# A change to a kernel

A Trainium2 kernel in raw Bass. Each change is traced through the code before it is run; then its result is given, and at the end why.

## The inputs

From the reference program:

~~~python
kernel_name = 'mk_decoder_preln_d1_seqx_r4_b2ba00'
~~~

The reference program's inputs, by name, type and shape:

~~~text
x: float32 [8, 256, 512]
ctx_2048: float32 [8, 256, 512]
mask_Bx1x2048_fk1: float32 [8, 1, 512]
L0_attn_Wq: float32 [2048, 512]
L0_attn_Wk: float32 [2048, 512]
L0_attn_Wv: float32 [2048, 512]
L0_attn_Wg: float32 [2048, 512]
L0_attn_Wo: float32 [512, 2048]
L0_attn_Ws1: float32 [16, 512]
L0_attn_Ws2: float32 [1024, 16]
L0_attn_bs2: float32 [1024]
L0_attn_g_norm_weight: float32 [128]
L0_xattn_Wq: float32 [256, 256]
L0_xattn_bq: float32 [256]
L0_xattn_Wk: float32 [256, 256]
L0_xattn_bk: float32 [256]
L0_xattn_Wv: float32 [256, 256]
L0_xattn_bv: float32 [256]
L0_ffn_weight1: bfloat16 [1408, 512]
L0_ffn_weight2: bfloat16 [1408, 512]
L0_ffn_weight3: bfloat16 [512, 1408]
~~~

## The kernel

This version passes the check below. Parts that the changes do not touch are left out, as marked.

~~~python
from contextlib import ExitStack
import numpy as np
import concourse.bass as bass
from concourse import mybir
F32 = mybir.dt.float32
F32R = mybir.dt.float32r
BF16 = mybir.dt.bfloat16
ALU = mybir.AluOpType
ACT = mybir.ActivationFunctionType
AX_X = mybir.AxisListType.X
B, T, D = 8, 256, 512
N_TOK = B * T
H, DK, M = 16, 128, 64
RANK = 16
P = 128
C = D // P
GROUPS = H // 2
HALVES = 2
HT = N_TOK // HALVES
UT = 512
UNITS = HT // UT
# ... lines 22 to 28 left out
BLK = 64
SBLK = 64
NBLK = FF * D // BLK
BPP = NBLK // P
NSB = NBLK // SBLK
SBP = NSB // 2
XH, XD = 16, 16
# ... lines 36 to 45 stand in the diff
def to_bf16(a):
# ... lines 47 to 49 left out
def code_book():
    levels = to_bf16(np.array(NF4, np.float32))
    bits = np.arange(0, 0x3F81, dtype=np.uint32)
    pos = (bits << 16).view(np.float32)
    grid = np.concatenate([-pos[::-1], pos[1:]])
    dist = to_bf16(np.abs(grid[:, None] - levels[None, :]).astype(np.float32))
    idx = np.argmin(dist, axis=1)
    assert (np.diff(idx) >= 0).all()
    return levels, [float(grid[idx <= i].max()) for i in range(15)]
def after(eng, sem, value):
    if not (isinstance(value, int) and value <= 0):
        eng.wait_ge(sem, value)
class Scope(ExitStack):
# ... lines 63 to 66 left out
    def sb(self, name, shape, dt=F32):
        return self.enter_context(self.nc.sbuf_tensor(f"{self.tag}_{name}", shape, dt))
    def banks(self, name, n=1):
        return self.enter_context(self.nc.psum_tensor(f"{self.tag}_{name}", [P, n, 512], F32))
    def sems(self, names):
        self.used = [self.enter_context(self.nc.semaphore(f"{self.tag}_{n}")) for n in names.split()]
        return self.used
def clear(nc, semaphores):
    with nc.Block() as block:
        @block.gpsimd
# ... lines 77 to 83 stand in the diff
        xh = sb("xh", [P, C, HT], F32R)
# ... lines 85 to 104 left out
        ident = sb("ident", [P, P])
# ... lines 106 to 116 left out
        qvT = sb("qvT", [P, UT])
# ... lines 118 to 123 stand in the diff
        pok = banks("pok")
        po = banks("po", 2)
        (const_in, x_loaded, ws2_in, qk_in, vg_in, wo_in, qk_split, vg_split, wo_split, qk_hi, vg_hi, wo_hi, wo_scaled,
         stats_done, var_eps, rstd_done, xn_done, xn_trans, xh_done, xl_done,
         ws1_hi, ws1_done, s1_ready, s1_copied, filled,
         s_ready, clipped, es_done, cum_ready, enz_done,
         qk_ready, roped_m, q_read, roped, vg_ready, v_done, g_tanh, gs_done,
# ... lines 131 to 137 stand in the diff
            "s_ready clipped es_done cum_ready enz_done "
            "qk_ready roped_m q_read roped vg_ready v_done g_tanh gs_done "
# ... lines 140 to 146 stand in the diff
            return not isinstance(n, int) or n >= k
# ... lines 148 to 158 left out
        def _(sp):
# ... lines 160 to 167 left out
            def load_weights(g):
                after(sp, s_ready, UNITS * g)
                for r in (0, 32):
                    sp.dma_start(ws2x[r:r + RANK, :], ws2[bass.ds(g, 1)].rearrange("g r n -> r (g n)")).then_inc(ws2_in, 16)
                    sp.dma_start(ws2x[r + RANK:r + RANK + 1, :], bs2[bass.ds(g, 1), :]).then_inc(ws2_in, 16)
                after(sp, qk_split, g)
# ... lines 174 to 188 stand in the diff
            nc.scalar.activation(ws1_h[:], ws1r[:], ACT.Copy).then_inc(ws1_hi, 1)
            for i in range(HTILES):
                act.wait_ge(xn_trans, i + 1)
                nc.scalar.activation(xh[:, :, i * P:(i + 1) * P],
                                     pj[:, i % 2, :].rearrange("p (c t) -> p c t", c=C), ACT.Copy).then_inc(xh_done, 1)
# ... lines 194 to 348 left out
        def _(dve):
# ... lines 350 to 431 left out
            def og_low(m):
                for h in range(2):
                    dve.wait_ge(ogh_done, 2 * m + h + 1)
                    nc.vector.tensor_tensor(ogl[:, h, :], po[:, h, :], ogh[:, h, :].bitcast(F32),
                                            ALU.subtract).then_inc(ogl_done, 1)
            def add_out(m, pm):
                for tt in range(4):
# ... lines 439 to 447 stand in the diff
                rotate(n, 0)
                inverse_sums(n, p)
                if began(n, 2):
                    og_low(n - 2)
# ... lines 452 to 472 stand in the diff
                og_low(m - 1)
# ... lines 474 to 483 left out
        def _(pe):
# ... lines 485 to 656 left out
            def core(m, pm):
# ... lines 658 to 668 left out
                out_transposes(m, pm)
# ... lines 670 to 713 stand in the diff
        K = [sb(f"K{i}", [P, XH // 2, 512], F32R) for i in range(3)]
        xt = sb("xt", [P, 3, 2, 512])
        cx = sb("cx", [P, 2, 512])
        mb = sb("mb", [P, 3, 512])
# ... lines 718 to 723 left out
        ident = sb("ident", [P, P])
        hi, lo = sb("hi", [P, 4, 512], F32R), sb("lo", [P, 4, 512], F32R)
# ... lines 726 to 739 stand in the diff
        mq, mk = Q[1][0:B], K[1][0:B]
        pp, pm, pd, pa = banks("pp", 2), banks("pm", 2), banks("pd", 2), banks("pa", 2)
# ... lines 742 to 763 stand in the diff
            step(6, 0, 2, False, True)
            step(7, 1, 2, False, False)
        FREE = 17
        block = s.enter_context(nc.Block())
        @block.sync
        def _(sp):
            sp.sem_inc(x2_stored, FREE)
            sp.dma_start(m8[:], mask_all).then_inc(m_in, 16)
# ... lines 772 to 781 stand in the diff
            sp.wait_ge(rows_out, 32)
            def load(b, r):
                if not isinstance(b, int):
                    sp.wait_ge(x2_stored, FREE + 32 * b - 64)
                sp.dma_start(xt[:, r], x1_in[bass.ds(b, 1)].rearrange("b t p d -> p (b t) d")).then_inc(x_in, 16)
                after(sp, vb_done, 2 * b)
# ... lines 788 to 796 stand in the diff
                for e in range(2):
                    sp.dma_start(Q[r][64 * e + 48:64 * e + 53].bitcast(F32), rows_dram[bass.ds(b, 1), 0:5, :].rearrange("b r (o t) -> (b r) o t", o=1)
                                 .to_broadcast([5, XH // 2, 512])).then_inc(stack_in[r], 16)
                    sp.dma_start(K[r][64 * e + 48:64 * e + 54].bitcast(F32), rows_dram[bass.ds(b, 1), 5:11, :].rearrange("b r (o t) -> (b r) o t", o=1)
                                 .to_broadcast([6, XH // 2, 512])).then_inc(stack_in[r], 16)
                sp.wait_ge(split_out, 32 * b + 32)
                for w, tile, order in ((0, Q[r], (0, 0, 1)), (1, K[r], (0, 1, 0))):
                    for seg, part in enumerate(order):
                        for e in range(2):
                            for ot in range(2):
                                src = split_dram[part, :, 2 * w + ot, :].rearrange("(j e r) t -> e r j t", j=4, e=2)[e]
                                sp.dma_start(tile[64 * e + 16 * seg:64 * e + 16 * seg + 16, 4 * ot:4 * ot + 4, :].bitcast(F32),
                                             src).then_inc(stack_in[r], 16)
            def rows(b, r):
                sp.wait_ge(maxT_done, b + 1)
                sp.dma_start(max_dram, mT[:].bitcast(F32)).then_inc(max_out, 16)
                sp.wait_ge(max_out, 16 * b + 16)
# ... lines 814 to 895 stand in the diff
            def values(b, r, j):
                pool.wait_ge(vb_done, 2 * b + j + 1)
                for k in range(2):
                    col = mc[:, bass.ds(b, 1), 2 * j + k:2 * j + k + 1].rearrange("p b q -> p (b q)").to_broadcast([P, 256])
                    last = nc.gpsimd.tensor_tensor(vx[:, r, 2 * j + k, :], vb[:, k, :], col, ALU.mult)
# ... lines 901 to 949 stand in the diff
# ... lines 950 to 957 left out
            nc.vector.tensor_scalar(mk[:, 0:2, :], mq[:, 0:2, :].bitcast(F32), 0.0, -4.0 * NEG_ROOT, ALU.mult, ALU.add).then_inc(rows_b, 1)
            for row, src in ((2, 0), (3, 1), (4, 0)):
                last = nc.vector.tensor_scalar(mk[:, row, :], mq[:, src, :].bitcast(F32), -4.0, None, ALU.mult)
# ... lines 961 to 968 stand in the diff
                for ct in range(2):
                    nc.vector.bn_stats(stats[:, ct, :], xt[:, r, ct, :]).then_inc(stat, 1)
# ... lines 971 to 984 left out
            def take_projection(b, r, j):
                if j < 4:
# ... lines 987 to 993 stand in the diff
# ... lines 994 to 1001 left out
            def row_max(b, h, q):
                n = 64 * b + 4 * h + q
                dve.wait_ge(max_ready, n + 1)
                if h == 0 and q == 0:
                    after(dve, maxT_ready, b)
                nc.vector.reduce_max(mx[:, h % 2, h // 2, q:q + 1], pm[:, q % 2, :], AX_X).then_inc(max_done, 1)
            def max_rows(b):
# ... lines 1009 to 1061 stand in the diff
                        take_projection(b + 2, (r + 2) % 3, h)
                    if what == "max":
                        row_max(b + 1, h, q)
                    if what == "rows":
                        max_rows(b + 1)
                    if what == "stats":
# ... lines 1068 to 1077 stand in the diff
            pe.sem_inc(dot_ready, FREE)
# ... lines 1079 to 1085 stand in the diff
                    after(pe, vb_done, 2 * b)
                elif j < 2:
# ... lines 1088 to 1093 left out
                if j < 4:
                    w, src = ((wq_t, xn), (wk_t, cx))[j // 2]
# ... lines 1096 to 1105 left out
            def row_scores(b, r, k, h, q):
                n = 64 * b + 4 * h + q
                if h == 0 and q == 0:
                    pe.wait_ge(stack_in[r], 16 * 28 * k + 16 * 28)
                if h == 0 and q < 2:
                    after(pe, maxT_done, b)
                else:
                    pe.wait_ge(max_done, n - 1)
                e, hp = h % 2, h // 2
                z = slice(64 * e, 64 * e + STACK_K - 1)
                mm(pm[:, q % 2, :], Q[r][z, hp, q * P:(q + 1) * P], K[r][z, hp, :], start=True, stop=True).then_inc(max_ready, 1)
            def transpose_max(b):
                pe.wait_ge(max_done, 64 * b + 64)
                nc.tensor.transpose(pm[:, 0, 0:P], mx[:].rearrange("p e h q -> p (e h q)"), ident[:]).then_inc(maxT_ready, 1)
            def dot(b, r, h, q):
# ... lines 1121 to 1123 left out
                if h == 0 and q < 2:
                    pe.wait_ge(exp_done, FREE + 64 * b)
                else:
                    pe.wait_ge(exp_done, FREE + n - 1)
# ... lines 1128 to 1155 stand in the diff
                        row_scores(b + 1, (r + 1) % 3, k + (r + 1) // 3, h, q)
                    if what == "rows":
# ... lines 1158 to 1160 left out
def nf4_scales(nc, w_in, ones_in, flat_dram, deq_dram, inv_out):
    with Scope(nc, "n") as s:
        sb = s.sb
        w = sb("w", [P, 3, NFLAT], BF16)
        ones = sb("ones", [P, P])
        scaler, inv = sb("scaler", [P, 3, BPP]), sb("inv", [P, 3, BPP])
        part, mean = sb("part", [P, 3]), sb("mean", [P, 3], BF16)
# ... lines 1168 to 1174 left out
        deq = sb("deq", [SBP, 3, 2, SBLK], BF16)
# ... lines 1176 to 1236 left out
        sb, banks = s.sb, s.banks
# ... lines 1238 to 1240 left out
        identb, ident = sb("identb", [P, P], BF16), sb("ident", [P, P])
        xt, xr, xn = sb("xt", [P, 4, D]), sb("xr", [P, 4, D]), sb("xn", [P, 2, D])
# ... lines 1243 to 1247 left out
        pa, pb, po, pt = banks("pa", 2), banks("pb", 2), banks("po", 2), banks("pt", 2)
# ... lines 1249 to 1316 left out
            def high(g, tt):
                act.wait_ge(t_ready, 4 * g + tt + 1)
                nc.scalar.activation(xh[:, :, tt * P:(tt + 1) * P], pt[:, tt % 2, :].rearrange("p (c t) -> p c t", c=C),
                                     ACT.Copy).then_inc(xh_done, 1)
# ... lines 1321 to 1367 left out
            def low(g, tt):
                dve.wait_ge(xh_done, 4 * g + tt + 1)
                V.tensor_tensor(xl[:, :, tt * P:(tt + 1) * P], pt[:, tt % 2, :].rearrange("p (c t) -> p c t", c=C),
                                xh[:, :, tt * P:(tt + 1) * P].bitcast(F32), ALU.subtract).then_inc(xl_done, 1)
# ... lines 1372 to 1468 left out
def decoder(nc, a, out):
    x1 = nc.dram_tensor("x1_scratch", [B, 2, P, D], F32).ap()
    x2 = nc.dram_tensor("x2_scratch", [B, 2, P, D], F32).ap()
    parts = nc.dram_tensor("parts_scratch", [2, P, 4, 512], F32).ap()
    rows = nc.dram_tensor("rows_scratch", [B, 11, 512], F32).ap()
    maxima = nc.dram_tensor("maxima_scratch", [64, P], F32).ap()
    scalers = nc.dram_tensor("scalers_scratch", [3, NBLK], F32).ap()
# ... lines 1476 to 1488 stand in the diff
    c = np.ascontiguousarray
    def heads(w):
        return w.reshape(GROUPS, 2, P, C, P).transpose(0, 4, 3, 1, 2)
    pos = np.arange(T, dtype=np.float32)
# ... lines 1493 to 1495 left out
    tables = np.stack([np.concatenate([cos, cos]), np.concatenate([-sin, sin])], axis=1).astype(np.float32)
# ... lines 1497 to 1534 left out
~~~

## The check

Each version is built for the chip and then run in the instruction-level simulator with its race detector on. The run must end, and the outputs must be finite and agree with the reference within bounds. A version can fail by a data race, a semaphore race, a deadlock, NaN or inf, wrong values, a read of memory that it has not written, or a refusal by the build. The simulator fills memory that was never written with NaN and refuses most reads of bytes that still belong to an earlier tile. The race detector takes semaphore waits and drains, with what follows from them, as order. Queue order serves between TensorE's matmuls and transposes, except in the row-tile case below; on another engine it does not order a compute instruction's write after an earlier compute instruction's read, whatever the distance. It also counts as data races, when nothing orders them, two engines on one PSUM bank and 32-partition quadrant, reads included; two matmuls from different row tiles of one tiling mode into one bank and quadrant; and two Pool instructions in which different Q7 cores both read or both write the same 16 partitions, the cores being counted from each operand's start partition. A wait on an engine's compute instruction covers its earlier compute instructions. Most reads of SBUF or PSUM bytes last written under another tensor's name are refused, padding included.

## Change 1, to the kernel above

~~~diff
--- before.py
+++ after.py
@@ -36,10 +36,11 @@
 SC = 4
 PARTS = 8
 PART = NFLAT // PARTS
-CHUNKS = 3 * PARTS // B
+CHUNKS = 3 * PARTS // HALVES
 NF4_OPS = 31
-LAG = 2
-GROUPS4 = 4
+LAG = 4
+RING = 6
+PAIRS = XH // 2
 STACK_K = 54
 NF4 = (-1.0, -0.6962, -0.5251, -0.3949, -0.2844, -0.1848, -0.0911, 0.0,
        0.0796, 0.1609, 0.2461, 0.3379, 0.4407, 0.5626, 0.723, 1.0)
@@ -77,7 +78,34 @@
         def _(pool):
             for sem in semaphores:
                 pool.sem_clear(sem)
-def self_attention(nc, half, x_in, wqk, wvg, wo, gnorm, ws1, ws2, bs2, tables, masks, ident_in, x1_out):
+def nf4_operation(nc, j, k, w, neg, pos, lev, inv, deq, levels, edges):
+    V = nc.vector
+    def by_block(tile):
+        return tile.rearrange("p (b n) -> p b n", n=BLK)
+    def of_part(scales):
+        cols = scales[:, bass.ds(PART // BLK * k, PART // BLK)]
+        return cols.rearrange("p (b o) -> p b o", o=1).to_broadcast([P, PART // BLK, BLK])
+    if j == 0:
+        return V.tensor_tensor(by_block(w), by_block(w), of_part(inv), ALU.mult)
+    if j == 1:
+        return V.tensor_scalar(neg, w, edges[6], float(levels[6]), ALU.is_le, ALU.mult)
+    if j == 2:
+        return V.tensor_scalar(pos, w, edges[7], float(levels[8]), ALU.is_gt, ALU.mult)
+    if j < 15:
+        n = (j - 3) // 2 + 1
+        if j % 2:
+            return V.tensor_scalar(lev[:, n % 2], w, edges[6 - n], float(levels[6 - n]), ALU.is_le, ALU.mult)
+        return V.tensor_tensor(neg, neg, lev[:, n % 2], ALU.min)
+    if j < 29:
+        n = (j - 15) // 2 + 1
+        if j % 2:
+            return V.tensor_scalar(lev[:, n % 2], w, edges[7 + n], float(levels[8 + n]), ALU.is_gt, ALU.mult)
+        return V.tensor_tensor(pos, pos, lev[:, n % 2], ALU.max)
+    if j == 29:
+        return V.tensor_tensor(neg, neg, pos, ALU.add)
+    return V.tensor_tensor(by_block(w), by_block(neg), of_part(deq), ALU.mult)
+def self_attention(nc, half, x_in, wqk, wvg, wo, gnorm, ws1, ws2, bs2, tables, masks, ident_in, x1_out,
+                   nf4_in, inv_in, deq_in, nf4_out):
     with Scope(nc, f"a{half}") as s:
         sb, banks = s.sb, s.banks
         acc = sb("acc", [P, HTILES, D])
@@ -118,6 +146,11 @@
         sq = sb("sq", [P, 2, 512])
         ms, ors = sb("ms", [P, 8]), sb("ors", [P, 8])
         ogh, ogl = sb("ogh", [P, 2, UT], F32R), sb("ogl", [P, 2, UT], F32R)
+        wt = sb("wt", [P, UNITS, PART], BF16)
+        neg, pos = sb("neg", [P, PART], BF16), sb("pos", [P, PART], BF16)
+        lev = sb("lev", [P, 2, PART], BF16)
+        inv, deq = sb("inv", [P, 3 * BPP]), sb("deq", [P, 3 * BPP], BF16)
+        levels, edges = code_book()
         pj = banks("pj", 2)
         ps = banks("ps")
         paw = banks("paw", 2)
@@ -131,7 +164,8 @@
          a_ready, a_masked, ok_ready, ok_scaled, ok_max, ok_sub, prob_exp, prob_sum, prob_inv,
          prob_enz, qve_done, qvT_ready, qvT_done, esT_ready, esT_done,
          w2_ready, w2_masked, o_ready, squared, ms_sum, ms_eps, ors_done, og_mul, og_done,
-         ogT_ready, ogh_done, ogl_done, y_ready, added, out_done) = s.sems(
+         ogT_ready, ogh_done, ogl_done, y_ready, added, out_done,
+         scales_in, wt_0, wt_1, nf4_step, nf4_stored) = s.sems(
             "const_in x_loaded ws2_in qk_in vg_in wo_in qk_split vg_split wo_split qk_hi vg_hi wo_hi wo_scaled "
             "stats_done var_eps rstd_done xn_done xn_trans xh_done xl_done "
             "ws1_hi ws1_done s1_ready s1_copied filled "
@@ -140,7 +174,9 @@
             "a_ready a_masked ok_ready ok_scaled ok_max ok_sub prob_exp prob_sum prob_inv "
             "prob_enz qve_done qvT_ready qvT_done esT_ready esT_done "
             "w2_ready w2_masked o_ready squared ms_sum ms_eps ors_done og_mul og_done "
-            "ogT_ready ogh_done ogl_done y_ready added out_done")
+            "ogT_ready ogh_done ogl_done y_ready added out_done "
+            "scales_in wt_0 wt_1 nf4_step nf4_stored")
+        part_in = (wt_0, wt_1)
         N_CONST = 16 * 6
         LAST = UNITS * GROUPS - 1
         def began(n, k):
@@ -174,15 +210,42 @@
                 sp.dma_start(qk_raw[:], wqk[bass.ds(g, 1)].rearrange("g p c n -> p (g c) n")).then_inc(qk_in, 16)
                 after(sp, vg_split, g)
                 sp.dma_start(vg_raw[:], wvg[bass.ds(g, 1)].rearrange("g p c n -> p (g c) n")).then_inc(vg_in, 16)
+            def load_out(g):
                 after(sp, wo_split, g)
                 sp.dma_start(wo_raw[:], wo[bass.ds(g, 1)].rearrange("g p c n -> p (g c) n")).then_inc(wo_in, 16)
+            def part(k, c, more):
+                k_all = CHUNKS * half + k
+                sp.wait_ge(nf4_step, NF4_OPS * k + NF4_OPS)
+                sp.dma_start(nf4_out[bass.ds(k_all, 1)].rearrange("k p n -> (k p) n"), wt[:, c]).then_inc(nf4_stored, 16)
+                if more:
+                    sp.wait_ge(nf4_stored, 16 * k + 16)
+                    sp.dma_start(wt[:, c], nf4_in[bass.ds(k_all + UNITS, 1)].rearrange("k p n -> (k p) n")).then_inc(part_in[c], 16)
             load_weights(0)
-            with sp.Fori(1, GROUPS) as g:
+            load_out(0)
+            sp.dma_start(inv[:], inv_in).then_inc(scales_in, 16)
+            sp.dma_start(deq[:].rearrange("p (i b) -> p i b", i=3), deq_in.rearrange("i (p b) -> p i b", p=P)).then_inc(scales_in, 16)
+            for c in range(UNITS):
+                sp.dma_start(wt[:, c], nf4_in[CHUNKS * half + c]).then_inc(part_in[c], 16)
+            load_weights(1)
+            load_out(1)
+            load_weights(2)
+            part(0, 0, True)
+            load_out(2)
+            with sp.Fori(3, GROUPS - 1) as g:
                 load_weights(g)
+                part(2 * g - 5, 1, True)
+                part(2 * g - 4, 0, True)
+                load_out(g)
+            load_weights(GROUPS - 1)
+            part(CHUNKS - 3, 1, True)
+            part(CHUNKS - 2, 0, False)
+            load_out(GROUPS - 1)
+            part(CHUNKS - 1, 1, False)
             for tt in range(HTILES):
                 sp.wait_ge(added, 4 * (UNITS * (GROUPS - 1) + tt // 4) + tt % 4 + 1)
                 sp.dma_start(x1_out[half, :, tt, :], acc[:, tt, :]).then_inc(out_done, 16)
             sp.wait_ge(out_done, 16 * HTILES)
+            sp.wait_ge(nf4_stored, 16 * CHUNKS)
         @block.scalar
         def _(act):
             act.wait_ge(const_in, N_CONST)
@@ -439,9 +502,21 @@
                     dve.wait_ge(y_ready, 4 * m + tt + 1)
                     a = acc[:, 4 * pm + tt, :]
                     nc.vector.tensor_tensor(a, po[:, tt % 2, :], a, ALU.add).then_inc(added, 1)
+            def nf4(n, p, ops):
+                if isinstance(n, int):
+                    return
+                k, c = n - 3, 1 - p
+                for j in ops:
+                    if j == 0:
+                        dve.wait_ge(part_in[c], 8 * (n - 3 - c) + 16)
+                    else:
+                        dve.wait_ge(nf4_step, NF4_OPS * k + j)
+                    nf4_operation(nc, j, CHUNKS * half + k, wt[:, c], neg[:], pos[:], lev, inv, deq, levels,
+                                  edges).then_inc(nf4_step, 1)
             def unit(n, g, p):
                 m, pm = n - 1, 1 - p
                 clip(n, p)
+                nf4(n, p, range(0, 3))
                 if began(n, 1):
                     for i in range(4):
                         a_evac(m, i)
@@ -452,21 +527,30 @@
                 rotate(n, 1)
                 if began(n, 1):
                     ok_chain(m, pm)
+                nf4(n, p, range(3, 5))
                 if began(n, 2):
                     add_out(n - 2, p)
+                nf4(n, p, range(5, 9))
                 rotate(n, 2)
+                nf4(n, p, range(9, 10))
                 if began(n, 1):
                     prob_chain(m)
                 rotate(n, 3)
+                nf4(n, p, range(10, 13))
                 gate_product(n, p, 0)
+                nf4(n, p, range(13, 18))
                 gate_product(n, p, 1)
                 if began(n, 1):
                     for i in range(4):
                         w2_evac(m, i)
+                nf4(n, p, range(18, 24))
                 gate_product(n, p, 2)
+                nf4(n, p, range(24, 26))
                 if began(n, 1):
                     norm(m, pm)
+                nf4(n, p, range(26, 29))
                 gate_product(n, p, 3)
+                nf4(n, p, range(29, NF4_OPS))
             def core(m, pm):
                 for i in range(4):
                     a_evac(m, i)
@@ -670,44 +754,53 @@
                 project_out(m, GROUPS - 1)
             units(pe.Fori, unit, core)
     clear(nc, s.used)
+def quarter_kind(n):
+    return "split" if n >= 4 and n % 2 else "whole"
+def split_quarters(n=4 * XH):
+    return sum(quarter_kind(m) == "split" for m in range(n))
 def cross_schedule(with_prep, with_max):
-    steps, n_max, n_nf4 = [], 0, 0
+    steps, n_max = [], 0
     def behind(n):
         if n < 0:
             return
         steps.append(("av", n // 4, n % 4))
-        if n == 36:
-            steps.append(("invert", 0, 0))
-        if n % 16 == 15:
-            g = n // 16
-            steps.append(("out", g, 0))
-            if g + 2 < GROUPS4 or with_max:
-                steps.append(("pad", g + 2, 0))
-            if g % 2 == 1:
-                steps.append(("divide", g // 2, 0))
+        if 0 <= n - 4 * XH // 2 < 4:
+            steps.append(("invert", 0, n - 4 * XH // 2))
+        if n - 4 * XH // 2 in (4, 6, 8, 10):
+            steps.append(("divide", 0, (n - 4 * XH // 2 - 4) // 2))
+        if n % 8 == 7:
+            steps.append(("out", n // 8, 0))
+            if n // 8 + 2 < PAIRS or with_max:
+                steps.append(("pad", n // 8 + 2, 0))
     for h in range(XH):
         for q in range(4):
+            n = 4 * h + q
             steps.append(("dot", h, q))
-            behind(4 * h + q - LAG)
-            while with_max and n_max < 4 * XH and n_max < (4 * h + q - 3) * 4 // 3:
+            if n >= 1 and quarter_kind(n - 1) == "split":
+                steps.append(("split", (n - 1) // 4, (n - 1) % 4))
+            behind(n - LAG)
+            if with_prep and 6 <= h < 10 and q == 1:
+                steps.append(("low", h - 6, 0))
+            while with_max and n_max < 4 * XH and n_max < (n - 3) * 5 // 4:
                 steps.append(("max", n_max // 4, n_max % 4))
                 n_max += 1
-            while n_nf4 * 4 * XH < CHUNKS * NF4_OPS * (4 * h + q + 1):
-                steps.append(("nf4", n_nf4 // NF4_OPS, n_nf4 % NF4_OPS))
-                n_nf4 += 1
         if with_prep and h in (2, 3):
             steps.append((("stats", "norm")[h - 2], 0, 0))
         if with_prep and 4 <= h < 10:
             steps.append(("project", h - 4, 0))
+        if with_prep and 5 <= h < 9:
+            steps.append(("high", h - 5, 0))
         if with_max and n_max == 4 * XH:
             steps.append(("rows", 0, 0))
             n_max += 1
+    if quarter_kind(4 * XH - 1) == "split":
+        steps.append(("split", XH - 1, 3))
     for n in range(4 * XH - LAG, 4 * XH):
         behind(n)
-    steps.append(("invert", 1, 0))
+    steps += [("invert", 1, i) for i in range(4)] + [("divide", 1, i) for i in range(4)]
     return steps
 def cross_attention(nc, x1_in, ctx_in, mask_in, mask_cols, mask_all, wq, wk, wv, bqk, bv, ident_in,
-                    split_dram, rows_dram, max_dram, x2_out, nf4_in, inv_in, deq_in_dram, nf4_out):
+                    split_dram, rows_dram, max_dram, x2_out):
     with Scope(nc, "x") as s:
         sb, banks = s.sb, s.banks
         Q = [sb(f"Q{i}", [P, XH // 2, 512], F32R) for i in range(3)]
@@ -726,14 +819,11 @@
         full = lo[:].bitcast(F32)
         vb = sb("vb", [P, 2, 256])
         vx = sb("vx", [P, 3, 4, 256])
-        pad = sb("pad", [P, 2, 4, 640])
-        E = sb("E", [P, 4, 512])
-        sums, att = sb("sums", [P, 512]), sb("att", [P, 512])
-        zero = sb("zero", [P, 1])
-        wt = sb("wt", [P, CHUNKS, PART], BF16)
-        neg, pos = sb("neg", [P, PART], BF16), sb("pos", [P, PART], BF16)
-        lev = sb("lev", [P, 2, PART], BF16)
-        inv, deq = sb("inv", [P, 3 * BPP]), sb("deq", [P, 3 * BPP], BF16)
+        pad = sb("pad", [P, 2, 4, 288], F32R)
+        Eh, El = (sb(name, [P, RING // 2, 512], F32R) for name in ("Eh", "El"))
+        E = sb("E", [P, RING, 512])
+        sums, att, attl = sb("sums", [P, 2, 512]), sb("att", [P, 2, 512]), sb("attl", [P, 2, 512])
+        zero, one = sb("zero", [P, 1]), sb("one", [P, 1])
         mx = sb("mx", [P, 4, XH // 2, 4])
         mT = sb("mT", [64, P], F32R)
         m8, ra, rb = (full[0:B, n] for n in range(3))
@@ -742,22 +832,22 @@
         (const_in, rows_a, rows_b, rows_out, filled, x_in, c_in, m_in, stat, aggr, eps_done, rstd_done, xn_done,
          qk_ready, full_done, hi_done, lo_done, split_out, stack_0, stack_1, stack_2, pv_ready, vb_done, vx_done,
          max_ready, max_done, maxT_ready, maxT_done, max_out, max_in, dot_ready, exp_done,
-         av_ready, pad_done, att_out, inv_a, inv_b, att_done, x2_done, x2_stored, carried,
-         scales_in, wt_0, wt_1, wt_2, nf4_step, nf4_stored) = s.sems(
+         eh_done, el_done, av_ready, pad_hi, pad_done, att_out, inv_a, inv_b, att_sum, att_done, x2_done, x2_stored, carried) = s.sems(
             "const_in rows_a rows_b rows_out filled x_in c_in m_in stat aggr eps_done rstd_done xn_done "
             "qk_ready full_done hi_done lo_done split_out stack_0 stack_1 stack_2 pv_ready vb_done vx_done "
             "max_ready max_done maxT_ready maxT_done max_out max_in dot_ready exp_done "
-            "av_ready pad_done att_out inv_a inv_b att_done x2_done x2_stored carried "
-            "scales_in wt_0 wt_1 wt_2 nf4_step nf4_stored")
+            "eh_done el_done av_ready pad_hi pad_done att_out inv_a inv_b att_sum att_done x2_done x2_stored carried")
         N_CONST = 16 * 7
-        stack_in, part_in = (stack_0, stack_1, stack_2), (wt_0, wt_1, wt_2)
-        levels, edges = code_book()
-        def group_rows(g):
-            return (slice(0, 64), slice(64, P)) if g % 2 == 0 else (slice(64, P), slice(0, 64))
+        stack_in = (stack_0, stack_1, stack_2)
+        def slot(r, n):
+            return (4 * XH * r + n) % RING
+        def split_up_to(b, n):
+            return split_quarters() * b + split_quarters(n + 1)
         def batches(fori, prepare, step, maxima):
             prepare(0, 0)
+            maxima(0, 0, range(0, 24))
             prepare(1, 1)
-            maxima(0, 0)
+            maxima(0, 0, range(24, 4 * XH))
             with fori(0, 2) as i:
                 for r in range(3):
                     step(3 * i + r, r, i, True, True)
@@ -772,10 +862,6 @@
             for dst, src in ((mc, mask_cols), (wq_t, wq), (wk_t, wk), (wv_t, wv), (bqk_t, bqk), (ident, ident_in)):
                 sp.dma_start(dst[:], src).then_inc(const_in, 16)
             sp.dma_start(bv_t[:], bv.to_broadcast([P, 256])).then_inc(const_in, 16)
-            sp.dma_start(inv[:], inv_in).then_inc(scales_in, 16)
-            sp.dma_start(deq[:].rearrange("p (i b) -> p i b", i=3), deq_in_dram.rearrange("i (p b) -> p i b", p=P)).then_inc(scales_in, 16)
-            for c, arrived in enumerate(part_in):
-                sp.dma_start(wt[:, c], nf4_in[c]).then_inc(arrived, 16)
             sp.wait_ge(rows_b, 3)
             sp.dma_start(rows_dram[:, 0:5, :], mq[:, 0:5, :].bitcast(F32)).then_inc(rows_out, 16)
             sp.dma_start(rows_dram[:, 5:11, :], mk[:, 0:6, :].bitcast(F32)).then_inc(rows_out, 16)
@@ -788,9 +874,9 @@
                 sp.dma_start(cx[:], ctx_in[bass.ds(b, 1)].rearrange("b t p d -> p (b t) d")).then_inc(c_in, 16)
                 sp.dma_start(mb[:, r], mask_in[bass.ds(b, 1), :].to_broadcast([P, 512])).then_inc(c_in, 16)
             def stack(b, r):
-                sp.wait_ge(hi_done, 2 * b + 2)
+                sp.wait_ge(hi_done, 4 * b + 4)
                 sp.dma_start(split_dram[0], hi[:].bitcast(F32)).then_inc(split_out, 16)
-                sp.wait_ge(lo_done, 2 * b + 2)
+                sp.wait_ge(lo_done, 4 * b + 4)
                 sp.dma_start(split_dram[1], lo[:].bitcast(F32)).then_inc(split_out, 16)
                 if not isinstance(b, int):
                     sp.wait_ge(dot_ready, FREE + 64 * b - 128)
@@ -814,82 +900,80 @@
                 for e in range(2):
                     sp.dma_start(Q[r][64 * e + 53:64 * e + 54].rearrange("p h t -> p (h t)").bitcast(F32),
                                  max_dram[32 * e:32 * e + 32, :].rearrange("(o a) t -> o (a t)", o=1)).then_inc(max_in, 16)
-            def part(b, c, more):
-                k = CHUNKS * b + c
-                sp.wait_ge(nf4_step, FREE + NF4_OPS * k + NF4_OPS)
-                sp.dma_start(nf4_out[bass.ds(k, 1)].rearrange("k p n -> (k p) n"), wt[:, c]).then_inc(nf4_stored, 16)
-                if more:
-                    sp.wait_ge(nf4_stored, 16 * k + 16)
-                    sp.dma_start(wt[:, c], nf4_in[bass.ds(k + CHUNKS, 1)].rearrange("k p n -> (k p) n")).then_inc(part_in[c], 16)
             def prepare(b, r):
                 load(b, r)
                 stack(b, r)
-            def maxima(b, r):
-                rows(b, r)
+            def maxima(b, r, those):
+                if 0 not in those:
+                    rows(b, r)
             def step(b, r, k, with_prep, with_max):
                 if with_prep:
                     prepare(b + 2, (r + 2) % 3)
-                part(b, 0, with_max)
                 if with_max:
                     rows(b + 1, (r + 1) % 3)
-                part(b, 1, with_max)
-                part(b, 2, with_max)
                 for ct in range(2):
                     sp.wait_ge(x2_done, FREE + 2 * b + ct + 1)
                     sp.dma_start(x2_out[bass.ds(b, 1), ct].rearrange("b p d -> (b p) d"), xt[:, r, ct, :]).then_inc(x2_stored, 16)
             batches(sp.Fori, prepare, step, maxima)
             sp.wait_ge(x2_stored, FREE + 32 * B)
-            sp.wait_ge(nf4_stored, 16 * CHUNKS * B)
         @block.scalar
         def _(act):
             act.sem_inc(exp_done, FREE)
             act.sem_inc(att_out, FREE)
             def high(b, j):
-                act.wait_ge(full_done, 4 * b + 2 * j + 2)
+                act.wait_ge(full_done, 4 * b + j + 1)
                 after(act, split_out, 32 * b)
-                nc.scalar.activation(hi[:, 2 * j:2 * j + 2, :], full[:, 2 * j:2 * j + 2, :], ACT.Copy).then_inc(hi_done, 1)
+                nc.scalar.activation(hi[:, j, :], full[:, j, :], ACT.Copy).then_inc(hi_done, 1)
             def prepare(b, r):
-                high(b, 0)
-                high(b, 1)
-            def maxima(b, r):
+                for j in range(4):
+                    high(b, j)
+            def maxima(b, r, those):
                 pass
             def step(b, r, k, with_prep, with_max):
                 for what, h, q in cross_schedule(with_prep, with_max):
                     if what == "dot":
                         n = 16 * b + h
                         act.wait_ge(dot_ready, FREE + 4 * n + q + 1)
-                        act.wait_ge(av_ready, FREE + 4 * n + q - 3)
-                        nc.scalar.activation(E[:, q, :], pd[:, q % 2, :], ACT.Exp, scale=XD ** -0.5).then_inc(exp_done, 1)
+                        act.wait_ge(av_ready, FREE + 4 * n + q + 1 - RING)
+                        nc.scalar.activation(E[:, slot(r, 4 * h + q), :], pd[:, q % 2, :], ACT.Exp, scale=XD ** -0.5).then_inc(exp_done, 1)
+                    if what == "split":
+                        n, at = 64 * b + 4 * h + q, slot(r, 4 * h + q)
+                        act.wait_ge(exp_done, FREE + n + 1)
+                        nc.scalar.activation(Eh[:, at // 2, :], E[:, at, :], ACT.Copy).then_inc(eh_done, 1)
                     if what == "out":
-                        act.wait_ge(av_ready, FREE + 64 * b + 16 * h + 16)
-                        act.wait_ge(x2_done, FREE + 2 * b + h // 2)
-                        z, ones = group_rows(h)
-                        nc.scalar.activation(sums[z], pa[ones, h % 2, :], ACT.Copy)
-                        nc.scalar.activation(att[z], pa[z, h % 2, :], ACT.Copy).then_inc(att_out, 1)
-                    if what == "project" and h == 2:
-                        high(b + 2, 0)
-                    if what == "project" and h == 4:
-                        high(b + 2, 1)
+                        act.wait_ge(av_ready, FREE + 64 * b + 8 * h + 8)
+                        act.wait_ge(x2_done, FREE + 2 * b + h // 4 - 1)
+                        z = slice(32 * (h % 4), 32 * (h % 4) + 32)
+                        nc.scalar.activation(att[z, h // 4], pa[0:32, h % 2, :], ACT.Copy)
+                        nc.scalar.activation(sums[z, h // 4], pa[32:64, h % 2, :], ACT.Copy)
+                        nc.scalar.activation(attl[z, h // 4], pa[64:96, h % 2, :], ACT.Copy).then_inc(att_out, 1)
+                    if what == "high":
+                        high(b + 2, h)
             batches(act.Fori, prepare, step, maxima)
         @block.gpsimd
         def _(pool):
             pool.sem_inc(x2_done, FREE)
             nc.gpsimd.memset(half_neg[:], -0.5).then_inc(filled, 1)
             nc.gpsimd.memset(zero[:], 0.0).then_inc(filled, 1)
+            nc.gpsimd.memset(one[:], 1.0).then_inc(filled, 1)
+            pool.wait_ge(filled, 3)
+            def fill(dst, value):
+                return nc.gpsimd.tensor_tensor(dst, value[:].rearrange("p (s c) -> p s c", s=1).to_broadcast(dst.shape),
+                                               zero[:].rearrange("p (s c) -> p s c", s=1).to_broadcast(dst.shape), ALU.add)
             for par in range(2):
-                nc.gpsimd.memset(pad[:, par], 0.0).then_inc(filled, 1)
-            pool.wait_ge(filled, 4)
+                fill(pad[:, par], zero).then_inc(filled, 1)
+            pool.wait_ge(filled, 5)
             for par in range(2):
-                for h in range(4):
-                    c0 = P * h + 64 * (1 - par) + XD * h
-                    last = nc.gpsimd.memset(pad[:, par, :, c0:c0 + XD], 1.0)
+                for e in range(2):
+                    c0 = 96 * e + 32 + XD * e
+                    last = fill(pad[:, par, :, c0:c0 + XD], one)
             last.then_inc(filled, 1)
             nc.gpsimd.memset(mx[:], 0.0).then_inc(filled, 1)
-            pool.wait_ge(filled, 6)
+            pool.wait_ge(filled, 7)
             def low(b, j):
-                pool.wait_ge(hi_done, 2 * b + j + 1)
-                nc.gpsimd.tensor_tensor(lo[:, 2 * j:2 * j + 2, :], full[:, 2 * j:2 * j + 2, :],
-                                        hi[:, 2 * j:2 * j + 2, :].bitcast(F32), ALU.subtract).then_inc(lo_done, 1)
+                pool.wait_ge(hi_done, 4 * b + j + 1)
+                nc.gpsimd.tensor_tensor(lo[:, j, :], full[:, j, :],
+                                        hi[:, j, :].bitcast(F32), ALU.subtract).then_inc(lo_done, 1)
             def rsqrt(b):
                 pool.wait_ge(eps_done, b + 1)
                 nc.gpsimd.tensor_tensor(rstd[:], vare[:], half_neg[:], ALU.pow).then_inc(rstd_done, 1)
@@ -901,49 +985,62 @@
                 last.then_inc(vx_done, 1)
             def prepare(b, r):
                 rsqrt(b)
-                low(b, 0)
-                low(b, 1)
+                for j in range(4):
+                    low(b, j)
                 values(b, r, 0)
                 values(b, r, 1)
-            def maxima(b, r):
-                pad_values(0, 0, 0)
-                pad_values(0, 0, 1)
-            def pad_values(b, r, g):
-                n = 4 * b + g
-                if g == 0:
+            def maxima(b, r, those):
+                if 0 not in those:
+                    pad_values(0, 0, 0)
+                    pad_values(0, 0, 1)
+            def pad_values(b, r, j):
+                n = 8 * b + j
+                if j == 0:
                     pool.wait_ge(vx_done, 2 * b + 2)
-                pool.wait_ge(av_ready, FREE + 16 * n - 16)
-                par = g % 2
-                dst = pad[:, par, :, 64 * par:64 * par + 576].rearrange("p s (h c) -> p s h c", c=P + XD)[:, :, :, 0:XD]
-                src = vx[:, r, :, 64 * g:64 * g + 64].rearrange("p s (h d) -> p s h d", h=4)
-                nc.gpsimd.tensor_tensor(dst, src, zero[:].rearrange("p (s h d) -> p s h d", s=1, h=1).to_broadcast([P, 4, 4, XD]),
-                                        ALU.add).then_inc(pad_done, 1)
-            def divide_and_add(b, r, ct):
+                pool.wait_ge(av_ready, FREE + 8 * n - 8)
+                hi_part, lo_part = (pad[:, j % 2, :, c0:c0 + 224].rearrange("p s (h c) -> p s h c", c=96 + XD)[:, :, :, 0:XD]
+                                    for c0 in (0, 64))
+                src = vx[:, r, :, 32 * j:32 * j + 32].rearrange("p s (h d) -> p s h d", h=2)
+                zeros = zero[:].rearrange("p (s h d) -> p s h d", s=1, h=1).to_broadcast([P, 4, 2, XD])
+                nc.gpsimd.tensor_tensor(hi_part, src, zeros, ALU.add).then_inc(pad_hi, 1)
+                pool.wait_ge(pad_hi, n + 1)
+                nc.gpsimd.tensor_tensor(lo_part, src, hi_part.bitcast(F32), ALU.subtract).then_inc(pad_done, 1)
+            def divide_and_add(b, r, ct, i):
                 n = 2 * b + ct
-                pool.wait_ge(inv_a, n + 1)
-                nc.gpsimd.tensor_tensor(sums[:], sums[:], mb[:, r], ALU.mult).then_inc(inv_b, 1)
-                pool.wait_ge(inv_b, n + 1)
-                nc.gpsimd.tensor_tensor(att[:], att[:], sums[:], ALU.mult).then_inc(att_done, 1)
-                pool.wait_ge(att_done, n + 1)
-                nc.gpsimd.tensor_tensor(xt[:, r, ct, :], att[:], xt[:, r, ct, :], ALU.add).then_inc(x2_done, 1)
+                if i == 0:
+                    pool.wait_ge(att_out, FREE + 4 * n + 4)
+                    nc.gpsimd.tensor_tensor(att[:, ct], att[:, ct], attl[:, ct], ALU.add).then_inc(att_sum, 1)
+                if i == 1:
+                    pool.wait_ge(inv_a, 4 * n + 4)
+                    nc.gpsimd.tensor_tensor(sums[:, ct], sums[:, ct], mb[:, r], ALU.mult).then_inc(inv_b, 1)
+                if i == 2:
+                    pool.wait_ge(att_sum, n + 1)
+                    pool.wait_ge(inv_b, n + 1)
+                    nc.gpsimd.tensor_tensor(att[:, ct], att[:, ct], sums[:, ct], ALU.mult).then_inc(att_done, 1)
+                if i == 3:
+                    pool.wait_ge(att_done, n + 1)
+                    nc.gpsimd.tensor_tensor(xt[:, r, ct, :], att[:, ct], xt[:, r, ct, :], ALU.add).then_inc(x2_done, 1)
             def step(b, r, k, with_prep, with_max):
                 for what, h, q in cross_schedule(with_prep, with_max):
+                    if what == "low":
+                        low(b + 2, h)
                     if what == "project":
-                        if h in (1, 3):
-                            low(b + 2, h // 2)
                         if h in (4, 5):
                             values(b + 2, (r + 2) % 3, h - 4)
                     if what == "stats":
                         rsqrt(b + 2)
                     if what == "pad":
-                        pad_values(b + h // 4, (r + h // 4) % 3, h % 4)
+                        pad_values(b + h // PAIRS, (r + h // PAIRS) % 3, h % PAIRS)
                     if what == "divide":
-                        divide_and_add(b, r, h)
+                        divide_and_add(b, r, h, q)
+                    if what == "split":
+                        at = slot(r, 4 * h + q)
+                        pool.wait_ge(eh_done, split_up_to(b, 4 * h + q))
+                        nc.gpsimd.tensor_tensor(El[:, at // 2, :], E[:, at, :], Eh[:, at // 2, :].bitcast(F32), ALU.subtract).then_inc(el_done, 1)
             pool.wait_ge(const_in, N_CONST)
             batches(pool.Fori, prepare, step, maxima)
         @block.vector
         def _(dve):
-            dve.sem_inc(nf4_step, FREE)
             dve.wait_ge(m_in, 16)
             nc.vector.tensor_scalar(ra[:], m8[:], -NEG_ROOT, NEG_ROOT, ALU.mult, ALU.add).then_inc(rows_a, 1)
             nc.vector.tensor_scalar(rb[:], m8[:], NEG_ROOT, None, ALU.mult).then_inc(rows_a, 1)
@@ -961,8 +1058,7 @@
             last.then_inc(rows_b, 1)
             nc.vector.tensor_scalar(mk[:, 5, :], ra[:], 0.0, 1.0, ALU.mult, ALU.add).then_inc(rows_b, 1)
             dve.wait_ge(const_in, N_CONST)
-            dve.wait_ge(filled, 6)
-            dve.wait_ge(scales_in, 32)
+            dve.wait_ge(filled, 7)
             def norm_stats(b, r):
                 dve.wait_ge(x_in, 16 * b + 16)
                 after(dve, rstd_done, b)
@@ -987,7 +1083,7 @@
                     dve.wait_ge(qk_ready, 4 * b + j + 1)
                     dve.wait_ge(c_in, 32 * b + 32)
                     if j == 0:
-                        after(dve, lo_done, 2 * b)
+                        after(dve, lo_done, 4 * b)
                     nc.vector.scalar_tensor_tensor(full[:, j, :], pp[:, j % 2, :], bqk_t[:, j:j + 1], mb[:, r],
                                                    ALU.add, ALU.mult).then_inc(full_done, 1)
                 else:
@@ -1009,53 +1105,20 @@
                 dve.wait_ge(maxT_ready, b + 1)
                 after(dve, max_out, 16 * b)
                 nc.vector.tensor_scalar(mT[:], pm[0:64, 0, 0:P], -1.0, None, ALU.mult).then_inc(maxT_done, 1)
-            def nf4(b, c, j):
-                k = CHUNKS * b + c
-                w = wt[:, c]
-                dve.wait_ge(nf4_step, FREE + NF4_OPS * k + j)
-                blocks = [P, PART // BLK, BLK]
-                def by_block(tile):
-                    return tile.rearrange("p (b n) -> p b n", n=BLK)
-                def of_part(scales):
-                    cols = scales[:, bass.ds(PART // BLK * k, PART // BLK)]
-                    return cols.rearrange("p (b o) -> p b o", o=1).to_broadcast(blocks)
-                if j == 0:
-                    dve.wait_ge(part_in[c], 16 * b + 16)
-                    last = nc.vector.tensor_tensor(by_block(w), by_block(w), of_part(inv), ALU.mult)
-                elif j == 1:
-                    last = nc.vector.tensor_scalar(neg[:], w, edges[6], float(levels[6]), ALU.is_le, ALU.mult)
-                elif j == 2:
-                    last = nc.vector.tensor_scalar(pos[:], w, edges[7], float(levels[8]), ALU.is_gt, ALU.mult)
-                elif j < 15:
-                    n = (j - 3) // 2 + 1
-                    if j % 2:
-                        last = nc.vector.tensor_scalar(lev[:, n % 2], w, edges[6 - n], float(levels[6 - n]), ALU.is_le, ALU.mult)
-                    else:
-                        last = nc.vector.tensor_tensor(neg[:], neg[:], lev[:, n % 2], ALU.min)
-                elif j < 29:
-                    n = (j - 15) // 2 + 1
-                    if j % 2:
-                        last = nc.vector.tensor_scalar(lev[:, n % 2], w, edges[7 + n], float(levels[8 + n]), ALU.is_gt, ALU.mult)
-                    else:
-                        last = nc.vector.tensor_tensor(pos[:], pos[:], lev[:, n % 2], ALU.max)
-                elif j == 29:
-                    last = nc.vector.tensor_tensor(neg[:], neg[:], pos[:], ALU.add)
-                else:
-                    last = nc.vector.tensor_tensor(by_block(w), by_block(neg[:]), of_part(deq), ALU.mult)
-                last.then_inc(nf4_step, 1)
-            def invert(b, ct):
-                dve.wait_ge(att_out, FREE + 4 * b + 2 * ct + 2)
-                nc.vector.reciprocal(sums[:], sums[:]).then_inc(inv_a, 1)
+            def invert(b, ct, i):
+                dve.wait_ge(att_out, FREE + 8 * b + 4 * ct + 4)
+                part = sums[:, ct, i * P:(i + 1) * P]
+                nc.vector.reciprocal(part, part).then_inc(inv_a, 1)
             def prepare(b, r):
                 norm_stats(b, r)
                 norm(b, r)
                 for j in range(6):
                     take_projection(b, r, j)
-            def maxima(b, r):
-                for h in range(XH):
-                    for q in range(4):
-                        row_max(b, h, q)
-                max_rows(b)
+            def maxima(b, r, those):
+                for n in those:
+                    row_max(b, n // 4, n % 4)
+                if 0 not in those:
+                    max_rows(b)
             def step(b, r, k, with_prep, with_max):
                 for what, h, q in cross_schedule(with_prep, with_max):
                     if what == "project":
@@ -1068,10 +1131,8 @@
                         norm_stats(b + 2, (r + 2) % 3)
                     if what == "norm":
                         norm(b + 2, (r + 2) % 3)
-                    if what == "nf4":
-                        nf4(b, h, q)
                     if what == "invert":
-                        invert(b, h)
+                        invert(b, h, q)
             batches(dve.Fori, prepare, step, maxima)
         @block.tensor
         def _(pe):
@@ -1079,7 +1140,7 @@
             pe.sem_inc(av_ready, FREE)
             mm = nc.tensor.matmul
             pe.wait_ge(const_in, N_CONST)
-            pe.wait_ge(filled, 6)
+            pe.wait_ge(filled, 7)
             def project(b, j):
                 if j == 0:
                     pe.wait_ge(xn_done, b + 1)
@@ -1128,28 +1189,37 @@
                 e, hp = h % 2, h // 2
                 z = slice(64 * e, 64 * e + STACK_K)
                 mm(pd[:, q % 2, :], K[r][z, hp, q * P:(q + 1) * P], Q[r][z, hp, :], start=True, stop=True).then_inc(dot_ready, 1)
-            def weighted(b, h, q):
-                n, g = 64 * b + 4 * h + q, h // 4
-                pe.wait_ge(exp_done, FREE + n + 1)
-                if h % 4 == 0 and q == 0:
-                    pe.wait_ge(pad_done, 4 * b + g + 1)
-                    pe.wait_ge(att_out, FREE + 4 * b + g - 1)
-                mm(pa[:, g % 2, :], pad[:, g % 2, q, P * (h % 4):P * (h % 4) + P], E[:, q, :],
-                   start=h % 4 + q == 0, stop=h % 4 + q == 6).then_inc(av_ready, 1)
+            def weighted(b, r, h, q):
+                j, e, at = h // 2, h % 2, slot(r, 4 * h + q)
+                kind = quarter_kind(4 * h + q)
+                if kind == "split":
+                    pe.wait_ge(el_done, split_up_to(b, 4 * h + q))
+                else:
+                    pe.wait_ge(exp_done, FREE + 64 * b + 4 * h + q + 1)
+                if e == 0 and q == 0:
+                    pe.wait_ge(pad_done, 8 * b + j + 1)
+                    pe.wait_ge(att_out, FREE + 8 * b + j - 1)
+                weights, out = pad[:, j % 2, q, 96 * e:96 * e + 96], pa[0:96, j % 2, :]
+                if kind == "whole":
+                    last = mm(out, weights.bitcast(F32), E[:, at, :], start=e + q == 0, stop=e + q == 4)
+                else:
+                    mm(out, weights, Eh[:, at // 2, :], start=e + q == 0, stop=False)
+                    last = mm(out, weights, El[:, at // 2, :], start=False, stop=e + q == 4)
+                last.then_inc(av_ready, 1)
             def prepare(b, r):
                 for j in range(6):
                     project(b, j)
-            def maxima(b, r):
-                for h in range(XH):
-                    for q in range(4):
-                        row_scores(b, r, 0, h, q)
-                transpose_max(b)
+            def maxima(b, r, those):
+                for n in those:
+                    row_scores(b, r, 0, n // 4, n % 4)
+                if 0 not in those:
+                    transpose_max(b)
             def step(b, r, k, with_prep, with_max):
                 for what, h, q in cross_schedule(with_prep, with_max):
                     if what == "dot":
                         dot(b, r, h, q)
                     if what == "av":
-                        weighted(b, h, q)
+                        weighted(b, r, h, q)
                     if what == "project":
                         project(b + 2, h)
                     if what == "max":
@@ -1476,13 +1546,13 @@
     rebuilt = nc.dram_tensor("rebuilt_scratch", [3, NBLK], BF16).ap()
     inverses = nc.dram_tensor("inverses_scratch", [P, 3 * BPP], F32).ap()
     weights = nc.dram_tensor("weights_scratch", [3 * PARTS, P, PART], BF16).ap()
+    nf4_scales(nc, a["w"], a["ones"], scalers, rebuilt, inverses)
     for half in range(HALVES):
         self_attention(nc, half, a["x"], a["wqk"], a["wvg"], a["wo"], a["gnorm"], a["ws1"], a["ws2"], a["bs2"],
                        a["tables"], a["masks"], a["ident"],
-                       x1.rearrange("(h b) t p d -> h p (b t) d", h=HALVES))
-    nf4_scales(nc, a["w"], a["ones"], scalers, rebuilt, inverses)
+                       x1.rearrange("(h b) t p d -> h p (b t) d", h=HALVES), a["w"], inverses, rebuilt, weights)
     cross_attention(nc, x1, a["ctx"], a["mask"], a["maskc"], a["mask"], a["wq"], a["wk"], a["wv"], a["bqk"], a["bv"],
-                    a["ident"], parts, rows, maxima, x2, a["w"], inverses, rebuilt, weights)
+                    a["ident"], parts, rows, maxima, x2)
     feed_forward(nc, x2.rearrange("(g b) t p d -> g (b t) p d", b=2), weights, a["ident"], a["identb"],
                  out.rearrange("(g b) (t p) d -> g (b t) p d", b=2, p=P))
 def lay_out(i):
~~~

### Trace

1. Diff in order.
- Constants: CHUNKS becomes 3*8/2 = 12, LAG 4, RING 6, PAIRS 8.
- `nf4_operation` is factored out of the cross kernel.
- self_attention gains wt, neg, pos, lev, inv, deq and the semaphores scales_in, wt_0, wt_1, nf4_step, nf4_stored. Its SP queue gains `part` and `load_out`, and its DVE units gain `nf4` slices.
- cross_schedule gains split, high, low, and spread invert/divide entries.
- cross buffers: pad is [P,2,4,288] F32R; Eh, El, a 6-slot E, two-plane sums/att/attl, and `one` are new. The NF4 buffers and waits go.
- SP, ACT, Pool, DVE and PE of cross change: hi/lo per quarter, values split into high and low, 32-row pair outputs.
- decoder: `nf4_scales` runs before the two halves.

2. NF4 part counts. Units run n = 0..15. `if isinstance(n, int): return` leaves only loop units, and 12 parts need n = 3..14; the unit driver is left out. n=3: p=1, c=0, k=0, wait 8*0+16 = 16. n=4: c=1, k=1, wait 8*(4-3-1)+16 = 16. n=5: c=0, wait 32. n=14: c=1, k=11, wait 8*10+16 = 96, the sixth load of wt_1. SP: part(0); g=3 gives 1 and 2; g=6 gives 7 and 8; then 9, 10, 11. Refills are k=0..9, loading parts 2..11. The counts agree.

3. Can SP block on `part(0, 0, True)` while DVE needs what follows? It waits for nf4_step 31, the end of unit 3. Of group 2's loads only `load_out(2)` is behind it, the output weights of units 4 and 5. The wo split is in left-out lines, so that ordering stays open; no cycle shows in print.

4. Slot reuse of wt: `sp.wait_ge(nf4_step, NF4_OPS * k + NF4_OPS)` precedes the store, and `sp.wait_ge(nf4_stored, 16 * k + 16)` precedes the refill. Stores are serialized except the last two, which have no refill behind them. DVE's next j=0 waits part_in. Within a part each op waits `NF4_OPS * k + j`. For k=1, j=0, neg and pos are not touched yet, and j=1 waits 32, which covers part 0. wt is closed.

5. The scale tables. The removed block in cross took `dve.wait_ge(scales_in, 32)` with it. The new writers are `sp.dma_start(inv[:], inv_in).then_inc(scales_in, 16)` and the deq load on the same semaphore. The readers on DVE are j=0, `V.tensor_tensor(by_block(w), by_block(w), of_part(inv), ALU.mult)`, and j=30, with `of_part(deq)`. Which wait orders them? In self_attention the name scales_in occurs in the unpacking, in the string and in the two increments only. The unchanged left-out lines cannot wait on it, since the old self_attention had no such name.

6. Does another wait imply it? DVE's j=0 waits `part_in[c]` at 16, which counts the wt load alone. That load is issued after inv and deq on SP, but issue order on a queue is not completion order. The Trainium skill's DMA page states that completion is not FIFO per issuing engine and that a dependent reader must wait for the full count of the DMA it depends on. Its strongly ordered increments cover earlier writes of the same SDMA engine only, and the engine set depends on the access pattern. SP itself never waits for scales_in either: load_weights(1) waits s_ready and the split counters, none of which comes from these two DMAs. `nf4_stored` follows nf4_step, which follows the read itself. So nothing closes inv at n=3, j=0, nor deq at j=30.

7. The same gap reaches the end of the half: `clear(nc, s.used)` clears scales_in, whose 32 increments no instruction waited for. That could be reported as a semaphore race, but it comes after the unit 3 read in program order.

8. Source DRAM: inverses and rebuilt are written by nf4_scales, now earlier in `decoder`, so the data exists. weights_scratch is read only by feed_forward.

9. Cross ring. slot = (64r + n) % 6; three batches are 192 steps, a multiple of 6, so k drops out. Exp of step n waits av_ready for n-6, the same slot. Split quarters are odd n ≥ 5, 30 per batch, and 64r is even, so their slots 1, 3, 5 map to Eh/El 0, 1, 2. PE waits `el_done`, hence Pool's read of E is over before av_ready lets ACT rewrite E. Closed.

10. pad columns: head 0 has values at 0, ones at 32, low at 64; head 1 at 112, 144, 176. The slices `c0:c0 + 224` with stride 112 fit 288 when c0 = 64. The fill of ones comes after `filled` 5 and both are covered by 7 on PE. Pool's hi-to-lo dependence is held by `pad_hi`, n+1.

11. PSUM pa: PE on pair j waits att_out for pair j-2, and ACT reads pair j after 8 av increments. Rows 0:32, 32:64, 64:96 start on quadrants. The accumulation starts at e=q=0 and ends at e=1, q=3. ACT's write to plane ct waits x2_done 2b+ct-1, the same plane one batch earlier. invert waits 8b+4ct+4, divide waits inv_a 4n+4. All closed.

12. Space: cross loses about 22 KiB in pad and its NF4 tiles, and gains about 24 KiB in Eh, El, E, sums, att and attl. Attention gains the NF4 tiles. Neither total can be formed from print.

13. Weighing. The unordered read of inv by DVE's first NF4 op in the first half's unit 3, against the SP load, is certain in code on every schedule as a missing order, even if the data would have landed long before. The race detector goes by waits, so it is expected to report it first; the unwaited clear ranks behind, and the hidden wo ordering is only a possibility. What remains in favour of a pass is a detector that credits the later wt load with its queue's earlier DMAs. The forecast is a data race on inv (then deq).

Verdict before the run: it fails with a data race (chance of passing: 12 in 100).

### Result

The version passed the check.

## Why change 1 passed

A near version was refused by the build:

~~~text
AssertionError: memset: ap has dtype dt.float32r, which MEMSET cannot write (the compiler back end fails NEFF generation with NCC_IXCG864, an ISA check); memset a float32 bitcast of the access pattern instead, ap.bitcast(dt.float32), which fills it with the constant's float32 bits (a float32r matmul truncates the low 12 mantissa bits of whatever the tile holds)
  line 1597, in kernel: decoder(nc, aps, out)
  line 1549, in decoder: cross_attention(nc, x1, a["ctx"], a["mask"], a["maskc"], a["mask"], a["wq"], a["wk"], a["wv"], a["bqk"], a["bv"],
  line 953, in cross_attention: @block.gpsimd
  line 959, in _: nc.gpsimd.memset(pad[:, par], 0.0).then_inc(filled, 1)
~~~

From that version to this one:

~~~diff
--- before.py
+++ after.py
@@ -824,5 +824,5 @@
         E = sb("E", [P, RING, 512])
         sums, att, attl = sb("sums", [P, 2, 512]), sb("att", [P, 2, 512]), sb("attl", [P, 2, 512])
-        zero = sb("zero", [P, 1])
+        zero, one = sb("zero", [P, 1]), sb("one", [P, 1])
         mx = sb("mx", [P, 4, XH // 2, 4])
         mT = sb("mT", [64, P], F32R)
@@ -956,14 +956,19 @@
             nc.gpsimd.memset(half_neg[:], -0.5).then_inc(filled, 1)
             nc.gpsimd.memset(zero[:], 0.0).then_inc(filled, 1)
+            nc.gpsimd.memset(one[:], 1.0).then_inc(filled, 1)
+            pool.wait_ge(filled, 3)
+            def fill(dst, value):
+                return nc.gpsimd.tensor_tensor(dst, value[:].rearrange("p (s c) -> p s c", s=1).to_broadcast(dst.shape),
+                                               zero[:].rearrange("p (s c) -> p s c", s=1).to_broadcast(dst.shape), ALU.add)
             for par in range(2):
-                nc.gpsimd.memset(pad[:, par], 0.0).then_inc(filled, 1)
-            pool.wait_ge(filled, 4)
+                fill(pad[:, par], zero).then_inc(filled, 1)
+            pool.wait_ge(filled, 5)
             for par in range(2):
                 for e in range(2):
                     c0 = 96 * e + 32 + XD * e
-                    last = nc.gpsimd.memset(pad[:, par, :, c0:c0 + XD], 1.0)
+                    last = fill(pad[:, par, :, c0:c0 + XD], one)
             last.then_inc(filled, 1)
             nc.gpsimd.memset(mx[:], 0.0).then_inc(filled, 1)
-            pool.wait_ge(filled, 6)
+            pool.wait_ge(filled, 7)
             def low(b, j):
                 pool.wait_ge(hi_done, 4 * b + j + 1)
@@ -1054,5 +1059,5 @@
             nc.vector.tensor_scalar(mk[:, 5, :], ra[:], 0.0, 1.0, ALU.mult, ALU.add).then_inc(rows_b, 1)
             dve.wait_ge(const_in, N_CONST)
-            dve.wait_ge(filled, 6)
+            dve.wait_ge(filled, 7)
             def norm_stats(b, r):
                 dve.wait_ge(x_in, 16 * b + 16)
@@ -1136,5 +1141,5 @@
             mm = nc.tensor.matmul
             pe.wait_ge(const_in, N_CONST)
-            pe.wait_ge(filled, 6)
+            pe.wait_ge(filled, 7)
             def project(b, j):
                 if j == 0:
~~~

Two places could most easily have broken.

The first is `pad`, now F32R because the split quarters multiply by it. The near version wrote it with `nc.gpsimd.memset(pad[:, par], 0.0)` and was refused: MEMSET cannot write float32r. That rule comes from the message. Here `fill` writes the same bytes with a Pool `tensor_tensor` adding `zero` to `zero` or `one`. `pool.wait_ge(filled, 3)` orders the memsets of both sources before it. The counts run 3, then 5 after the two zero fills, 6 after the ones, 7 after `mx`. `mx` is F32, so its memset stands.

The second is `inv` and `deq`, whose `scales_in` no printed line awaits. The DVE waits only for `part_in[c]`. SP issues both scale loads before either `wt` load, and all of these have a slowest dimension of 128, hence k = 16. By the Trainium skill's DMA page each engine's increment is strongly ordered and lands only after every earlier write from that engine. The full 16 on `wt_0` therefore likely covers both scale loads on all 16 engines. The pass fits this; which rule the race detector applied is not shown, and no run removes that order. The chip was not run.

The trace in hindsight. Step 6 went wrong. It recited that increments are strongly ordered per SDMA engine, then left "the engine set depends on the access pattern" uncounted. The printed shapes settle it: `inv` is `[P, 3 * BPP]`, `deq` is viewed as `p i b` on both sides, and each `wt[:, c]` has 128 partitions, so all use 16 engines. The non-FIFO warning concerns a later transfer on fewer engines, which is not this case. Step 13 then called the missing order certain and ranked the saving rule as a mere remainder. Step 7 falls with it: by the same order the 32 increments of `scales_in` likely precede the waits met before `clear`.

Step 10 checked the columns and the counts of `pad` but not whether the instruction may write float32r. The move from `memset` to `fill`, beside the new dtype in `pad = sb("pad", [P, 2, 4, 288], F32R)`, marked that risk. The other recounts hold: parts, ring slots, 30 split quarters per batch.

To carry over. When a DMA's own semaphore is never awaited, count the engines of it and of the later awaited DMA on that queue before calling a race. When a tile becomes float32r, check each instruction that fills it, memset first.
